# A change to a kernel

A Trainium2 kernel in raw Bass. Each change is traced through the code before it is run; then its result is given, and at the end why.

## The inputs

From the reference program:

~~~python
kernel_name = 'mk_xattn_ffn_d1_seqx_r2_1e09b0'
~~~

The reference program's inputs, by name, type and shape:

~~~text
x: float32 [32, 512, 512]
ctx_1024: float32 [32, 512, 512]
L0_xattn_igate_w: float32 [8, 1536]
L0_xattn_igate_b: float32 [8]
L0_xattn_fgate_w: float32 [8, 1536]
L0_xattn_fgate_b: float32 [8]
L0_xattn_out_w: float32 [512]
L0_ffn_attn_mask: bool [2048, 2048]
L0_ffn_Wg: float32 [512, 16]
L0_ffn_Wq: float32 [16, 512, 64]
L0_ffn_bq: float32 [16, 64]
L0_ffn_Wkv: float32 [16, 512, 128]
L0_ffn_bkv: float32 [16, 128]
L0_ffn_Wo: float32 [16, 64, 512]
L0_ffn_bo: float32 [512]
L0_ffn_ln_g: float32 [512]
L0_ffn_ln_b: float32 [512]
~~~

## The kernel

This version passes the check below. Parts that the changes do not touch are left out, as marked.

~~~python
from contextlib import ExitStack
import concourse.bass as bass
from concourse import mybir
ALU = mybir.AluOpType
ACT = mybir.ActivationFunctionType
AX = mybir.AxisListType
F32 = mybir.dt.float32
BF16 = mybir.dt.bfloat16
P = 128
MASKED = -1.0e30
LOWEST = -3.0e38
LN_EPS = 1e-5
DEN_EPS = 1e-6
class Rings:
    def __init__(self, steps, chunks):
        self.steps, self.chunks = steps, chunks
        self.transposed, self.small = {}, {}
        for g in steps:
            for kind, G in (("ctx", g + 8), ("hat", g + 8), ("x1", g - 3)):
                if 0 <= G < chunks:
                    self.transposed[kind, G] = len(self.transposed) + 1
            for slot in range(3):
                key = self.gate_key(g, slot)
                if key is not None:
                    self.small[key] = len(self.small) + 1
    def gate_key(self, g, slot):
        kind = (("gates", "columns", "logits"), ("cumsum", "g_rows", None), ("m_columns", None, None),
                ("rows", "router", None))[g % 4][slot]
        n = {"router": g // 4 - 1, "logits": g // 4 - 2}.get(kind, g // 4 + 1)
        return (kind, n) if kind and 0 <= n < self.chunks // 4 else None
def inner(G):
    return G - G // 4
def outer(G):
    return G + 1 - (G + 1) // 4
def log_at(G, kind):
    base = 3 * G - (G + 3) // 4
    if G % 4:
        return base + 1 + ("inter", 0, 1).index(kind)
    return base + 1 + kind
def after(eng, sem, value):
    if value > 0:
        eng.wait_ge(sem, value)
def recurrence_stage(nc, scope, nb, args, x1_dram, keep):
    x, ctx, consts, gate_w, gate_b, out_w, wg = args
    logits_all, rstd_all, moments = keep
    S, E = x.shape[1:]
    NC, KC, NH = S // P, E // P, 8
    DH = E // NH
    V = DH + 1
    NE = logits_all.shape[2]
    NG = 2 * NH
    GC = NG + NH
    CHUNKS = nb * NC
    AHEAD, BEHIND = 13, 5
    XR, CR, TR, HR, VR, NR = 20, 14, 9, 3, 3, 4
    steps = range(-AHEAD, CHUNKS + BEHIND)
    order = Rings(steps, CHUNKS)
    def sb(name, shape, dt=F32):
        return scope.enter_context(nc.sbuf_tensor("rec_" + name, shape, dt))
    def psum(name):
        return scope.enter_context(nc.psum_tensor("rec_" + name, [P, 4 * P], F32))
    def sem(name):
        return scope.enter_context(nc.semaphore("rec_" + name))
    xr = sb("x_ring", [P, XR, E])
    cin = sb("ctx_ring", [P, CR, E])
    xh = sb("x_hat", [P, HR, E])
    qt = sb("q_t", [P, TR, KC, P])
    kt = sb("k_t", [P, TR, KC, P])
    v1 = sb("v_one", [P, VR, NH, V])
    kw = sb("k_weighted", [P, 2, NH, DH])
    dmat = [sb(f"d{e}", [P, KC, P]) for e in range(2)]
    cmat = [sb(f"c{e}", [P, KC, P]) for e in range(2)]
    em = [sb(f"em{i}", [P, KC, P]) for i in range(2)]
    qe = [sb(f"q_inter{i}", [P, KC, P]) for i in range(2)]
    num = sb("num", [P, NR, NH, V])
    sq = sb("squares", [P, NH, DH])
    hn = [sb(f"hn{i}", [P, NH, DH]) for i in range(2)]
# ... lines 78 to 84 left out
    mask_bf = sb("mask_bf", [P, KC, P], BF16)
    sel_g = sb("sel_g", [P, 2, KC, P], BF16)
    sel_m = sb("sel_m", [P, 2, KC, P], BF16)
    sel_q = sb("sel_q", [P, 2, KC, P], BF16)
    gw_in = sb("gate_w_in", [P, 3, KC, NG])
# ... lines 90 to 97 left out
    mhalf = sb("minus_half", [P, NH])
    deps = sb("den_eps", [P, 1])
    leps = sb("ln_eps", [P, 1])
    gsb = sb("gate_rows", [P, P])
    gates = [sb(f"gates{p}", [P, NC, 32]) for p in range(2)]
    absf = sb("abs_f", [P, NC, NH])
    lnf = sb("ln_f", [P, NC, NH])
    negf = sb("neg_f", [P, NC, NH])
    logf = sb("log_f", [P, NC, NH])
    cums = sb("cums", [P, NC, NH])
    gm = sb("gm", [P, 2, NC, NH])
    rest1 = sb("rest1", [P, 2, NC, NH])
    mrow = sb("m_rows", [NH, S])
    floor = sb("floor", [NH, S])
    exarg = sb("ex_arg", [P, 2, NC, NH])
    ex = [sb(f"ex{p}", [P, 2, NC, NH]) for p in range(2)]
    rin = sb("rows_in", [P, NC, 2, 4, NH], BF16)
    rows = [sb(f"rows{p}", [P, S], BF16) for p in range(2)]
    xstat = sb("x_stat", [P, 2, 6])
    xagg = sb("x_agg", [P, 4, 2])
    xve = sb("x_ve", [P, 2])
    xrn = sb("x_rn", [P, 4, 2])
    ystat = sb("y_stat", [P, 2, 6])
    yve = sb("y_ve", [P, NC])
    dab = sb("den_abs", [P, 2, NH])
    den = sb("den", [P, 2, NH])
    dsq = sb("den_sq", [P, 2, NH])
    ssum = sb("ssum", [P, 2, NH])
    harg = sb("harg", [P, 2, NH])
    hrs = sb("hrs", [P, 2, NH])
    l_ps = psum("l_ps")
    s_ps = [psum(f"s_ps{e}") for e in range(2)]
    o_ps = [psum(f"o_ps{e}") for e in range(2)]
    u_ps = psum("u_ps")
    tp_ps = psum("tp_ps")
    sm_ps = psum("sm_ps")
    x_in = [sem(f"x_in{i}") for i in range(8)]
    c_in = [sem(f"c_in{i}") for i in range(8)]
    x1_st = [sem(f"x1_st{i}") for i in range(4)]
    const_in, setup, link_s, mean_set, means = sem("const_in"), sem("setup"), sem("setup_link"), sem("mean_set"), sem("means")
    pool_set = sem("pool_set")
    x_link, x_var, x_ve, x_pow, x_rs = sem("x_link"), sem("x_var"), sem("x_ve_done"), sem("x_pow"), sem("x_rs")
    x_hat = sem("x_hat_done")
    tp_full, tp_read = sem("tp_full"), sem("tp_read")
    sm_full, sm_read = sem("sm_full"), sem("sm_read")
    abs_done, exp_done, ln_done, logf_done = sem("abs_done"), sem("exp_done"), sem("ln_done"), sem("logf_done")
    negf_done, negm_done = sem("negf_done"), sem("negm_done")
    part0, rest0, part1, rin_done = sem("part0"), sem("rest0"), sem("part1"), sem("rin_done")
    ex_done = sem("ex_done")
    v1_done, kw_done, qe_done, dec_done = sem("v1_done"), sem("kw_done"), sem("qe_done"), sem("dec_done")
    l_full, l_read, s_full, c_done = sem("l_full"), sem("l_read"), sem("s_full"), sem("c_done")
    o_full, o_read, u_full, st_done = sem("o_full"), sem("o_read"), sem("u_full"), sem("st_done")
    dab_done, den_done, dsq_done, sq_done = sem("dab_done"), sem("den_done"), sem("dsq_done"), sem("sq_done")
    ssum_done, harg_done = sem("ssum_done"), sem("harg_done")
    hrs_done, hn_done, hw_done, x1_done = sem("hrs_done"), sem("hn_done"), sem("hw_done"), sem("x1_done")
    y_link, y_var, y_ve, y_rs = sem("y_link"), sem("y_var"), sem("y_ve_done"), sem("y_rs")
    NLOADS = 9
    def valid(G):
        return 0 <= G < CHUNKS
    def dram_tile(t, G):
        return t[G // NC, G % NC * P:(G % NC + 1) * P, :]
    def small(eng, sig, key, step=0):
        after(eng, sig, order.small[key] + step)
    block = scope.enter_context(nc.Block())
    @block.sync
    def _(sp):
        for dst, src in ((ident[:], consts[0]), (triu[:], consts[1]), (ones[:], consts[2]), (gw_in[:], gate_w),
                         (gbias[:], gate_b), (w8[:], out_w), (wr[:], wg),
                         (kt[:].rearrange("p t k s -> p (t k s)")[:, 0:16 * P], consts[4:20].rearrange("n p f -> p n f")),
                         (qt[:].rearrange("p t k s -> p (t k s)")[:, 0:5 * P], consts[20:25].rearrange("n p f -> p n f"))):
            sp.dma_start(dst, src).then_inc(const_in, 16)
        def load_x(G):
            after(sp, x_var, G - 7)
            if G >= XR:
                sp.wait_ge(x1_st[G % 4], 16 * ((G - XR) // 4 + 1))
                sp.wait_ge(y_var, G - XR + 1)
                sp.wait_ge(tp_full, order.transposed["x1", G - XR])
            sp.dma_start(xr[:, G % XR, :], dram_tile(x, G)).then_inc(x_in[G % 8], 16)
        def load_ctx(G):
            old = G - CR
            if G >= 8:
                sp.wait_ge(tp_full, order.transposed["ctx", G - 8])
            after(sp, v1_done, old + 1)
            if old >= 0:
                sp.wait_ge(kw_done, outer(old))
            sp.dma_start(cin[:, G % CR, :], dram_tile(ctx, G)).then_inc(c_in[G % 8], 16)
        def store(G):
            sp.wait_ge(x1_done, G + 1)
            after(sp, x1_st[G % 4], 16 * (G // 4))
            sp.dma_start(dram_tile(x1_dram, G), xr[:, G % XR, :]).then_inc(x1_st[G % 4], 16)
        for g in steps:
            if valid(g + 13):
                load_x(g + 13)
            if valid(g + 12):
                load_ctx(g + 12)
            if valid(g - 3):
                store(g - 3)
        for i in range(4):
            sp.wait_ge(x1_st[i], 16 * (CHUNKS // 4))
    @block.gpsimd
    def _(pool):
        nc.gpsimd.memset(mean_w[:], 1.0 / E).then_inc(mean_set, 1)
        nc.gpsimd.memset(v1[:], 1.0)
        for p in range(2):
            nc.gpsimd.memset(rows[p][:], 0.0)
        nc.gpsimd.memset(rin[:], 0.0)
        nc.gpsimd.memset(deps[:], (DH * LN_EPS) ** 0.5 * DEN_EPS)
        nc.gpsimd.memset(leps[:], LN_EPS)
        nc.gpsimd.memset(floor[:], LOWEST)
        nc.gpsimd.memset(mhalf[:], -0.5).then_inc(pool_set, 1)
        pool.wait_ge(pool_set, 1)
        pool.wait_ge(setup, 1)
        def weigh_keys(G):
            n, c = divmod(G, NC)
            pool.wait_ge(ex_done, n + 1)
            if outer(G) > 2:
                pool.wait_ge(u_full, outer(G) - 2)
            pool.wait_ge(c_in[G % 8], 16 * (G // 8 + 1))
            w = ex[n % 2][:, 0, c, :].unsqueeze(2).broadcast_to([P, NH, DH])
            nc.gpsimd.tensor_tensor(kw[:, outer(G) % 2], cin[:, G % CR, :].rearrange("p (h d) -> p h d", h=NH), w,
                                    ALU.mult).then_inc(kw_done, 1)
        def values(G):
            n, c = divmod(G, NC)
            small(pool, sm_read, ("columns", n))
            if G >= VR:
                pool.wait_ge(o_full, G - VR + 1)
                pool.wait_ge(u_full, outer(G - VR))
            pool.wait_ge(c_in[G % 8], 16 * (G // 8 + 1))
            mean = gates[n % 2][:, c, NG:GC].unsqueeze(2).broadcast_to([P, NH, DH])
            nc.gpsimd.tensor_tensor(v1[:, G % VR, :, 0:DH], cin[:, G % CR, :].rearrange("p (h d) -> p h d", h=NH), mean,
                                    ALU.subtract).then_inc(v1_done, 1)
        def input_scales(G):
            i = G % 4
            pool.wait_ge(x_ve, G // 2 + 1)
            after(pool, x_hat, G - 2)
            nc.gpsimd.tensor_tensor(xrn[:, i:i + 2, 0], xve[:], mhalf[:, 0:2], ALU.pow).then_inc(x_pow, 1)
        def head_scales(G):
            pool.wait_ge(dsq_done, G + 1)
            pool.wait_ge(ssum_done, G + 1)
            nc.gpsimd.tensor_tensor(harg[:, G % 2], dsq[:, G % 2], ssum[:, G % 2], ALU.add).then_inc(harg_done, 1)
            pool.wait_ge(harg_done, G + 1)
            after(pool, hn_done, G - 1)
            nc.gpsimd.tensor_tensor(hrs[:, G % 2], harg[:, G % 2], mhalf[:], ALU.pow).then_inc(hrs_done, 1)
        def log_forget(n):
            pool.wait_ge(ln_done, n + 1)
            pool.wait_ge(negf_done, n + 1)
            if n:
                small(pool, sm_full, ("cumsum", n - 1))
            nc.gpsimd.tensor_tensor(logf[:], negf[:], lnf[:], ALU.add).then_inc(logf_done, 1)
        def first_rest(n):
            pool.wait_ge(part0, n + 1)
            nc.gpsimd.tensor_tensor(rest1[:], gm[:], rin[:, :, :, 0, :].rearrange("p c a h -> p a c h"), ALU.subtract
                                    ).then_inc(rest0, 1)
        def second_rest(n):
            pool.wait_ge(part1, n + 1)
            nc.gpsimd.tensor_tensor(rin[:, :, :, 2, :], rest1[:].rearrange("p a c h -> p c a h"), rin[:, :, :, 1, :],
                                    ALU.subtract).then_inc(rin_done, 1)
        def out_weights(G):
            h = hn[G % 2][:].rearrange("p h d -> p (h d)")
            pool.wait_ge(hn_done, G + 1)
            nc.gpsimd.tensor_tensor(h, h, w8[:], ALU.mult).then_inc(hw_done, 1)
        def token_scales(n):
            pool.wait_ge(y_ve, n + 1)
            nc.gpsimd.tensor_tensor(rstd_all[:, :, n], yve[:], mhalf[:, 0:NC], ALU.pow).then_inc(y_rs, 1)
        for g in steps:
            n = g // 4 + 1
            if valid(g + 9) and g % 2:
                input_scales(g + 9)
            if 0 <= n < nb and g % 4 == 1:
                log_forget(n)
            if 0 <= n < nb and g % 4 == 3:
                second_rest(n)
            if valid(g + 1):
# ... lines 271 to 277 left out
            if valid(g - 4) and g % 4 == 3:
                token_scales(g // 4 - 1)
            if 0 <= n < nb and g % 4 == 2:
                first_rest(n)
        pool.wait_ge(y_rs, nb)
    @block.tensor
    def _(pe):
# ... lines 285 to 288 left out
        mm.then_inc(means, 1)
        pe.wait_ge(setup, 1)
        pe.wait_ge(pool_set, 1)
        def turn(src, key):
            after(pe, tp_read, order.transposed[key] - 1)
            for k in range(KC):
                mm = nc.tensor.transpose(tp_ps[:, k * P:(k + 1) * P], src[:, k * P:(k + 1) * P], ident[:])
            mm.then_inc(tp_full, 1)
        def turn_ctx(G):
            pe.wait_ge(c_in[G % 8], 16 * (G // 8 + 1))
            turn(cin[:, G % CR, :], ("ctx", G))
        def turn_hat(G):
            pe.wait_ge(x_hat, G + 1)
            turn(xh[:, G % HR, :], ("hat", G))
        def turn_x1(G):
            pe.wait_ge(x1_done, G + 1)
            turn(xr[:, G % XR, :], ("x1", G))
        def gate_group(key):
            kind, n = key
            small(pe, sm_read, key, -1)
            if kind == "gates":
                pe.wait_ge(tp_read, order.transposed["hat", NC * n + NC - 1])
                for j in range(2 * KC):
                    src, w, k = (kt, gk, j) if j < KC else (qt, gq, j - KC)
                    for c in range(NC):
                        mm = nc.tensor.matmul(sm_ps[32 * c:32 * c + 32, 0:P], w[:, k, :], src[:, (NC * n + c) % TR, k, :],
                                              start=(j == 0), stop=(j == 2 * KC - 1))
            elif kind == "columns":
                mm = nc.tensor.transpose(sm_ps[:, 0:P], gsb[:], ident[:])
            elif kind == "cumsum":
                pe.wait_ge(logf_done, n + 1)
                lf = logf[:].rearrange("p c h -> p (c h)")
                nc.tensor.matmul(sm_ps[:, 0:NC * NH], triu[:], lf, start=True, stop=False)
                for d in range(1, NC):
                    mm = nc.tensor.matmul(sm_ps[:, d * NH:NC * NH], ones[:], lf[:, 0:(NC - d) * NH],
                                          start=False, stop=(d == NC - 1))
            elif kind == "g_rows":
                small(pe, sm_read, ("cumsum", n))
                for c in range(NC):
                    mm = nc.tensor.transpose(sm_ps[0:NH, c * P:(c + 1) * P], gm[:, 0, c, :], ident[:])
            elif kind == "m_columns":
                for c in range(NC):
                    nc.tensor.transpose(sm_ps[:, c * NH:(c + 1) * NH], mrow[:, c * P:(c + 1) * P], ident[0:NH, 0:NH])
                for c in range(NC):
                    o = (NC + c) * NH
                    mm = nc.tensor.matmul(sm_ps[:, o:o + NH], mrow[:, (c + 1) * P - 1:(c + 1) * P].broadcast_to([NH, P]),
                                          ident[0:NH, 0:NH], start=True, stop=True)
            elif kind == "rows":
                pe.wait_ge(rin_done, n + 1)
                o = sm_ps[0:64, 0:256].bitcast(BF16)
# ... lines 339 to 350 left out
        def scores(g):
            t = g % TR
            pe.wait_ge(tp_read, order.transposed["hat", g])
            after(pe, c_done, 2 * g)
            for k in range(KC):
                for e in range(2):
                    r = slice(DH * e, DH * (e + 1))
                    mm = nc.tensor.matmul(s_ps[e][:, k * P:(k + 1) * P], kt[r, t, k, :], qt[r, t, k, :],
                                          start=True, stop=True)
            mm.then_inc(s_full, 1)
        def log_inter(G):
            n, c = divmod(G, NC)
            small(pe, sm_read, ("rows", n))
            after(pe, l_read, log_at(G, "inter") - 1)
            src = rows[n % 2]
            for k in range(KC):
                o = l_ps[:, k * P:(k + 1) * P]
                nc.tensor.matmul(o, sel_q[:, 0, k, :], src[:, c * P:(c + 1) * P], start=(k == 0), stop=False)
                mm = nc.tensor.matmul(o, sel_q[:, 1, k, :], src[:, c * P - 1:c * P].broadcast_to([P, P]),
                                      start=False, stop=(k == KC - 1))
            mm.then_inc(l_full, 1)
        def log_decay(G, e):
            n, c = divmod(G, NC)
            small(pe, sm_read, ("rows", n))
            after(pe, l_read, log_at(G, e) - 1)
            cols = rows[n % 2][:, c * P:(c + 1) * P]
            nc.tensor.matmul(l_ps[:], ident_bf[:], mask_bf[:].rearrange("p k s -> p (k s)"), start=True, stop=False)
            nc.tensor.matmul(l_ps[:], cols, sel_g[:, e].rearrange("p k s -> p (k s)"), start=False, stop=False)
            for k in range(KC):
                mm = nc.tensor.matmul(l_ps[:, k * P:(k + 1) * P], sel_m[:, e, k, :], cols, start=False, stop=(k == KC - 1))
            mm.then_inc(l_full, 1)
        def products(g):
            c = g % NC
            pe.wait_ge(v1_done, g + 1)
            after(pe, o_read, 2 * g)
            if c > 0:
                pe.wait_ge(qe_done, inner(g))
                pe.wait_ge(st_done, outer(g - 1))
                for k in range(KC):
                    for s in range(0, P, DH):
                        for e in range(2):
                            r = slice(DH * e, DH * (e + 1))
                            nc.tensor.matmul(o_ps[e][s:s + DH, k * V:(k + 1) * V], qe[g % 2][r, k, s:s + DH],
                                             state[r, k, :], start=(k == 0), stop=False)
            for e in range(2):
                pe.wait_ge(c_done, 2 * g + e + 1)
                for k in range(KC):
                    for s in range(0, P, DH):
                        mm = nc.tensor.matmul(o_ps[e][s:s + DH, k * V:(k + 1) * V], cmat[e][:, k, s:s + DH],
                                              v1[:, g % VR, 2 * k + e, :], start=(c == 0),
                                              stop=(c == 0 or k == KC - 1))
            mm.then_inc(o_full, 1)
        def updates(g):
            pe.wait_ge(kw_done, outer(g))
            after(pe, st_done, outer(g) - 1)
            for k in range(KC):
                for e in range(2):
                    h = 2 * k + e
                    mm = nc.tensor.matmul(u_ps[DH * e:DH * (e + 1), k * V:(k + 1) * V], kw[:, outer(g) % 2, h, :],
                                          v1[:, g % VR, h, :], start=True, stop=True)
            mm.then_inc(u_full, 1)
        for g in steps:
# ... lines 413 to 446 left out
    def _(act):
        nc.scalar.preload_act_table_set("natural_log_exp_and_others")
        act.wait_ge(setup, 1)
        act.wait_ge(pool_set, 1)
        def put(dst, kind, G, scale=1.0):
            act.wait_ge(tp_full, order.transposed[kind, G])
            nc.scalar.activation(dst.rearrange("p k s -> p (k s)"), tp_ps[:], ACT.Copy, scale=scale).then_inc(tp_read, 1)
        def put_ctx(G):
            after(act, s_full, G - TR + 1)
            put(kt[:, G % TR], "ctx", G)
        def put_hat(G):
            after(act, s_full, G - TR + 1)
            if G - TR > 0:
                act.wait_ge(qe_done, inner(G - TR))
            put(qt[:, G % TR], "hat", G, DH ** -0.5)
        def put_x1(G):
            after(act, sm_full, order.small["router", G // NC - 1] if G >= NC else 0)
            put(yt[:, G % NC], "x1", G)
        def exponential(G, kind, dst):
            act.wait_ge(l_full, log_at(G, kind))
            nc.scalar.activation(dst[:].rearrange("p k s -> p (k s)"), l_ps[:], ACT.Exp).then_inc(l_read, 1)
        def inter_weights(G):
            if G >= 2:
                after(act, qe_done, inner(G - 2))
                after(act, dec_done, 2 * ((G - 2) // 4) + min((G - 2) % 4, 2))
            exponential(G, "inter", em[G % 2])
        def decay(g):
            after(act, st_done, outer(g - 1))
            act.wait_ge(l_read, log_at(g, "inter"))
            for k in range(KC):
                ins = nc.scalar.activation(decayed[:, k, :], state[:, k, :], ACT.Copy, scale=em[g % 2][:, k, P - 1:P])
            ins.then_inc(dec_done, 1)
        def decay_matrix(G, e):
            after(act, c_done, 2 * (G - 1) + e + 1)
            exponential(G, e, dmat[e])
        def numerators(g):
            act.wait_ge(o_full, g + 1)
            if g >= NR:
                act.wait_ge(hn_done, g - NR + 1)
            for e in range(2):
                nc.scalar.activation(num[:, g % NR].rearrange("p (k e) d -> p e k d", e=2)[:, e],
                                     o_ps[e][:, 0:KC * V].rearrange("p (k d) -> p k d", k=KC), ACT.Copy
                                     ).then_inc(o_read, 1)
        def sum_sizes(G):
            act.wait_ge(o_read, 2 * G + 2)
            after(act, den_done, G - 1)
            nc.scalar.activation(dab[:, G % 2], num[:, G % NR, :, DH], ACT.Abs).then_inc(dab_done, 1)
        def squares(G):
            act.wait_ge(o_read, 2 * G + 2)
            after(act, ssum_done, G)
            nc.scalar.activation(sq[:], num[:, G % NR, :, 0:DH], ACT.Square).then_inc(sq_done, 1)
        def denominators(G):
            act.wait_ge(den_done, G + 1)
            after(act, harg_done, G - 1)
            nc.scalar.activation(dsq[:, G % 2], den[:, G % 2], ACT.Square, bias=deps[:, 0:1], scale=(DH * LN_EPS) ** 0.5
                                 ).then_inc(dsq_done, 1)
        def input_variances(G):
            act.wait_ge(x_var, G + 2)
            after(act, x_pow, G // 2)
            nc.scalar.activation(xve[:], xagg[:, G % 4:G % 4 + 2, 1], ACT.Identity, bias=leps[:, 0:1]).then_inc(x_ve, 1)
        def token_variances(n):
            act.wait_ge(y_var, NC * (n + 1))
            after(act, y_rs, n)
            nc.scalar.activation(yve[:], moments[:, n, :, 1], ACT.Identity, bias=leps[:, 0:1]).then_inc(y_ve, 1)
        def parts(n, i):
            if i == 0:
                act.wait_ge(negm_done, n + 1)
                if n:
                    small(act, sm_full, ("rows", n - 1))
                nc.scalar.activation(rin[:, :, :, 0, :], gm[:].rearrange("p a c h -> p c a h"), ACT.Copy).then_inc(part0, 1)
            else:
                act.wait_ge(rest0, n + 1)
                nc.scalar.activation(rin[:, :, :, 1, :], rest1[:].rearrange("p a c h -> p c a h"), ACT.Copy
                                     ).then_inc(part1, 1)
        def normalise(G):
            act.wait_ge(x_rs, G // 2 + 1)
            if G >= HR:
                act.wait_ge(tp_full, order.transposed["hat", G - HR])
            nc.scalar.activation(xh[:, G % HR, :], xr[:, G % XR, :], ACT.Identity, bias=xrn[:, G % 4, 1:2],
                                 scale=xrn[:, G % 4, 0:1]).then_inc(x_hat, 1)
        def log_sigmoid(n):
            small(act, sm_read, ("columns", n))
            after(act, logf_done, n)
            nc.scalar.activation(negf[:], gates[n % 2][:, :, NH:NG], ACT.Relu, scale=-1.0).then_inc(negf_done, 1)
            nc.scalar.activation(absf[:], gates[n % 2][:, :, NH:NG], ACT.Abs).then_inc(abs_done, 1)
            act.wait_ge(abs_done, n + 1)
            nc.scalar.activation(lnf[:], absf[:], ACT.Exp, scale=-1.0).then_inc(exp_done, 1)
            act.wait_ge(exp_done, n + 1)
            nc.scalar.activation(lnf[:], lnf[:], ACT.Ln, bias=1.0).then_inc(ln_done, 1)
        def gate_weights(n):
            small(act, sm_read, ("m_columns", n))
            if n >= 2:
                act.wait_ge(den_done, NC * (n - 1))
                act.wait_ge(kw_done, 3 * (n - 1))
            nc.scalar.activation(ex[n % 2][:], exarg[:], ACT.Exp).then_inc(ex_done, 1)
        for g in steps:
            n = g // 4 + 1
            if valid(g + 8):
                put_ctx(g + 8)
            if 0 <= n < nb and g % 4 == 3:
                parts(n, 1)
            if valid(g + 1) and (g + 1) % 4:
# ... lines 549 to 570 left out
            if valid(g + 1):
                decay_matrix(g + 1, 1)
            if 0 <= n < nb and g % 4 == 0:
                log_sigmoid(n)
            if 0 <= n < nb and g % 4 == 2:
                parts(n, 0)
                gate_weights(n)
# ... lines 578 to 580 left out
    def _(dve):
        vec = nc.vector
        k = [0]
        def link(ins):
            k[0] += 1
            ins.then_inc(link_s, 1)
            dve.wait_ge(link_s, k[0])
        raw = kt[:].rearrange("p t k s -> p (t k s)")
        more = qt[:].rearrange("p t k s -> p (t k s)")
        flat2 = "p e k s -> p (e k s)"
        dve.wait_ge(const_in, 16 * NLOADS)
        vec.memset(gk[:], 0.0)
        vec.memset(wrc[:], 0.0)
        link(vec.memset(gq[:], 0.0))
        vec.tensor_tensor(gk[:, :, 0:NG], gw_in[:, 1], gw_in[:, 2], ALU.add)
        vec.tensor_copy(gk[:, :, NG:GC], more[:, 4 * P:4 * P + KC * NH].rearrange("p (k h) -> p k h", k=KC))
        vec.tensor_scalar(gq[:, :, 0:NG], gw_in[:, 0], DH ** 0.5, None, ALU.mult)
        vec.tensor_scalar(w8[:], w8[:], DH ** 0.5, None, ALU.mult)
        vec.tensor_copy(ident_bf[:], ident[:])
        vec.tensor_copy(mask_bf[:], more[:, 0:P].unsqueeze(1).broadcast_to([P, KC, P]))
        vec.tensor_copy(sel_g[:].rearrange(flat2), raw[:, 0:8 * P])
        vec.tensor_copy(sel_m[:].rearrange(flat2), raw[:, 8 * P:16 * P])
        m4 = raw[:, 8 * P:16 * P].rearrange("p (e k s) -> p e k s", e=2, k=KC)
        for e in range(2):
            o = slice(DH * e, DH * (e + 1))
            vec.tensor_copy(sel_q[:, 0, :, o], m4[:, e, :, o])
            vec.tensor_scalar(sel_q[:, 1, :, o], m4[:, e, :, o], -1.0, None, ALU.mult)
        vec.memset(state[:], 0.0)
        dve.wait_ge(means, 1)
        vec.tensor_tensor(wrc[:, :, 0:NE], wr[:], sm_ps[:, 0:NE].unsqueeze(1).broadcast_to([P, KC, NE]), ALU.subtract
                          ).then_inc(setup, 1)
        dve.wait_ge(setup, 1)
        dve.wait_ge(pool_set, 1)
        def weigh(g, e):
            dve.wait_ge(s_full, g + 1)
            dve.wait_ge(l_read, log_at(g, e))
            if g:
                dve.wait_ge(o_full, g)
            vec.tensor_tensor(cmat[e][:].rearrange("p k s -> p (k s)"), s_ps[e][:],
                              dmat[e][:].rearrange("p k s -> p (k s)"), ALU.mult).then_inc(c_done, 1)
        def inter_queries(G):
            dve.wait_ge(l_read, log_at(G, "inter"))
            if G >= 2:
                dve.wait_ge(o_full, G - 1)
            vec.tensor_tensor(qe[G % 2][:], qt[:, G % TR], em[G % 2][:], ALU.mult).then_inc(qe_done, 1)
        def advance(g):
            c = g % NC
            up = u_ps[:, 0:KC * V].rearrange("p (k d) -> p k d", k=KC)
            dve.wait_ge(u_full, outer(g))
            if c == 0:
                vec.tensor_copy(state[:], up).then_inc(st_done, 1)
            else:
                dve.wait_ge(dec_done, 2 * (g // 4) + c)
                vec.tensor_tensor(state[:], decayed[:], up, ALU.add).then_inc(st_done, 1)
        def peaks(G):
            n, c = divmod(G, NC)
            dve.wait_ge(dab_done, G + 1)
            dve.wait_ge(ex_done, n + 1)
            after(dve, dsq_done, G - 1)
            vec.tensor_tensor(den[:, G % 2], dab[:, G % 2], ex[n % 2][:, 1, c, :], ALU.max).then_inc(den_done, 1)
        def variances(G):
            dve.wait_ge(sq_done, G + 1)
            after(dve, harg_done, G - 1)
            vec.tensor_reduce(ssum[:, G % 2], sq[:], AX.X, ALU.add).then_inc(ssum_done, 1)
        def head_norm(G):
            dve.wait_ge(hrs_done, G + 1)
            after(dve, x1_done, G - 1)
            vec.tensor_tensor(hn[G % 2][:], num[:, G % NR, :, 0:DH],
                              hrs[:, G % 2].unsqueeze(2).broadcast_to([P, NH, DH]), ALU.mult).then_inc(hn_done, 1)
        def input_moments(G):
            dve.wait_ge(x_in[G % 8], 16 * (G // 8 + 1))
            if G >= 4:
                dve.wait_ge(x_rs, G // 2 - 1)
            vec.bn_stats(xstat[:, G % 2, :], xr[:, G % XR, :]).then_inc(x_link, 1)
            dve.wait_ge(x_link, G + 1)
            vec.bn_aggr(xagg[:, G % 4, :], xstat[:, G % 2, :]).then_inc(x_var, 1)
        def input_offsets(G):
            i = G % 4
            dve.wait_ge(x_pow, G // 2 + 1)
            vec.tensor_scalar(xrn[:, i, 1:2], xagg[:, i, 0:1], xrn[:, i, 0:1], -1.0, ALU.mult, ALU.mult)
            vec.tensor_scalar(xrn[:, i + 1, 1:2], xagg[:, i + 1, 0:1], xrn[:, i + 1, 0:1], -1.0, ALU.mult, ALU.mult
                              ).then_inc(x_rs, 1)
        def residual(G):
            x1 = xr[:, G % XR, :]
            dve.wait_ge(hw_done, G + 1)
            vec.tensor_tensor(x1, x1, hn[G % 2][:].rearrange("p h d -> p (h d)"), ALU.add).then_inc(x1_done, 1)
        def token_moments(G):
            dve.wait_ge(x1_done, G + 1)
            vec.bn_stats(ystat[:, G % 2, :], xr[:, G % XR, :]).then_inc(y_link, 1)
            dve.wait_ge(y_link, G + 1)
            vec.bn_aggr(moments[:, G // NC, G % NC, :], ystat[:, G % 2, :]).then_inc(y_var, 1)
        flat = "p c h -> p (c h)"
        def gate_step(key):
            kind, n = key
            p = n % 2
            small(dve, sm_full, key)
            if kind == "gates":
                vec.tensor_scalar(gsb[:], sm_ps[:, 0:P], gbias[:, 0:1], None, ALU.add).then_inc(sm_read, 1)
            elif kind == "columns":
                after(dve, v1_done, NC * (n - 1))
                vec.tensor_copy(gates[p][:].rearrange("p c g -> p (c g)"), sm_ps[:, 0:P]).then_inc(sm_read, 1)
            elif kind == "cumsum":
                vec.tensor_copy(cums[:].rearrange(flat), sm_ps[:, 0:NC * NH])
                after(dve, rest0, n)
                vec.tensor_tensor(gm[:, 0], gates[p][:, :, 0:NH], sm_ps[:, 0:NC * NH].rearrange("p (c h) -> p c h", c=NC),
                                  ALU.add).then_inc(sm_read, 1)
            elif kind == "g_rows":
                vec.tensor_tensor_scan(mrow[:], sm_ps[0:NH, :], floor[:], LOWEST, ALU.max, ALU.max
                                       ).then_inc(sm_read, 1)
            elif kind == "m_columns":
                small(dve, sm_read, ("cumsum", n))
                mcol = sm_ps[:, 0:2 * NC * NH].rearrange("p (j c h) -> p j c h", j=2, c=NC)
                after(dve, ex_done, n)
                vec.tensor_scalar(gm[:, 1], mcol[:, 0], -1.0, None, ALU.mult).then_inc(negm_done, 1)
                vec.tensor_tensor(exarg[:, 0], gm[:, 0], mcol[:, 1], ALU.subtract)
                vec.tensor_tensor(exarg[:, 1], cums[:], mcol[:, 0], ALU.subtract).then_inc(sm_read, 1)
            elif kind == "rows":
                vec.tensor_copy(rows[p][0:64, :], sm_ps[0:64, 0:256].bitcast(BF16)).then_inc(sm_read, 1)
            elif kind == "router":
                vec.tensor_copy(lsb[:], sm_ps[:, 0:P]).then_inc(sm_read, 1)
            elif kind == "logits":
                vec.tensor_copy(logits_all[:, :, :, n],
                                sm_ps[:, 0:P].rearrange("p (c h) -> p c h", c=NC)[:, :, 0:NE]).then_inc(sm_read, 1)
        for g in steps:
            if valid(g):
# ... lines 706 to 738 left out
    def __init__(self, NB, S, E, NE, DH):
        self.NB, self.S, self.E, self.NE, self.DH = NB, S, E, NE, DH
        self.TOP = NB // NE
        self.PK = NE * self.TOP
        self.G = P // NB
        self.NC = S // P
        self.T = P // self.G
        self.KC = E // P
        assert self.PK == NB and self.TOP == 2 and self.T % 8 == 0
def expert_stage(nc, scope, z, keep, x1_dram, wqkv, bqkv, wo_in, vecs, consts, tables, gather, prepared, vall, att):
# ... lines 749 to 752 left out
    W3, DH, KC, NE, NC, NB = 3 * z.DH, z.DH, z.KC, z.NE, z.NC, z.NB
    UNITS, RING, EARLY = NE * NC, 6, 6
    K = 4 * NE
    NI = NB + 1 + NC
    def sb(name, shape, dt=F32):
        return scope.enter_context(nc.sbuf_tensor("exp_" + name, shape, dt))
    def psum(name):
        return scope.enter_context(nc.psum_tensor("exp_" + name, [P, 4 * P], F32))
    def sem(name):
        return scope.enter_context(nc.semaphore("exp_" + name))
# ... lines 763 to 809 left out
        def weights(g):
            sp.dma_start(w[:, 4 * g:4 * g + 4], wqkv[:, 4 * g:4 * g + 4]).then_inc(w_in[g], 16)
# ... lines 812 to 830 left out
        def fetch(m):
            c, h = divmod(m, NE)
            if h == 0:
                pool.wait_ge(rowid_done, c + 1)
            if m >= RING:
                pool.wait_ge(transposed, m - RING + 1)
            for i in range(2):
                nc.gpsimd.indirect_dma_start(
                    xg[m % RING][:, i, :], None, x1_rows,
                    bass.IndirectOffsetOnAxis(ap=rowid[:, c, h, i:i + 1], axis=0)).then_inc(rows_in[m % RING], 16)
        def products(m):
            pool.wait_ge(q_read, m + 1)
            if m >= 4:
                pool.wait_ge(att_done, m - 3)
            q = qk[m % 4][:, :, 0:DH].unsqueeze(2).broadcast_to([P, 2, 2, DH])
            k = qk[m % 4][:, :, DH:2 * DH].unsqueeze(1).broadcast_to([P, 2, 2, DH])
            nc.gpsimd.tensor_tensor(prod[m % 4][:].rearrange("p (i j) d -> p i j d", i=2), q, k, ALU.mult
                                    ).then_inc(prod_done, 1)
# ... lines 849 to 856 left out
        def weight_means(h):
            pe.wait_ge(w_in[h // 4], 16)
            if h >= 2:
                pe.wait_ge(mean_read, h - 1)
            for k in range(KC):
                mm = nc.tensor.matmul(m_ps[h % 2][:, 0:W3], mean[:], w[:, h, k, :], start=(k == 0), stop=(k == KC - 1))
            mm.then_inc(mean_full, 1)
        def transposes(m):
            pe.wait_ge(rows_in[m % RING], 32 * (m // RING + 1))
            if m >= 2:
                pe.wait_ge(evicted, 2 * (m - 1))
            for i in range(2):
                for k in range(KC):
                    mm = nc.tensor.transpose(t_ps[m % 2][i][:, k * P:(k + 1) * P], xg[m % RING][:, i, k * P:(k + 1) * P],
                                             ident[:])
            mm.then_inc(transposed, 1)
        def projections(m):
            c, h = divmod(m, NE)
            pe.wait_ge(evicted, 2 * (m + 1))
            pe.wait_ge(centred, h + 1)
            if m >= 2:
                pe.wait_ge(q_read, m - 1)
            for i in range(2):
                for k in range(KC):
                    mm = nc.tensor.matmul(q_ps[m % 2][:, i * W3:(i + 1) * W3], gt[m % 2][:, i, k, :], w[:, h, k, :],
                                          start=(k == 0), stop=(k == KC - 1))
            mm.then_inc(q_full, 1)
        at = ident[:].rearrange("p (b j t) -> p b j t", j=4, t=4)
        def by_row(where, table):
            for c in range(NC):
                for j in range(4):
                    mm = nc.tensor.matmul(m_ps[0][32 * j:32 * j + 32, P * where + 32 * c:P * where + 32 * c + 32],
                                          table(c),
                                          at[:, :, j], start=True, stop=True)
            return mm
# ... lines 892 to 922 left out
        def router_exp(c):
            act.wait_ge(shifted, c + 1)
            nc.scalar.activation(probs_all[:, c], probs_all[:, c], ACT.Exp).then_inc(exp_done, 1)
        def copy_means(h):
            act.wait_ge(mean_full, h + 1)
            nc.scalar.activation(wm[:, h, :], m_ps[h % 2][:, 0:W3], ACT.Copy).then_inc(mean_read, 1)
        def evict(m):
            act.wait_ge(transposed, m + 1)
            if m >= 2:
                act.wait_ge(q_full, m - 1)
            for i in range(2):
                nc.scalar.activation(gt[m % 2][:, i].rearrange("p k s -> p (k s)"), t_ps[m % 2][i][:], ACT.Copy
                                     ).then_inc(evicted, 1)
# ... lines 936 to 958 left out
    def _(dve):
        vec = nc.vector
        n = [0]
        def link(ins):
            n[0] += 1
            ins.then_inc(link_s, 1)
            dve.wait_ge(link_s, n[0])
        full = [P, NE, NB]
        iota = iotab[:, 0:NB].unsqueeze(1).broadcast_to(full)
        base = iotab[:, NB:NB + 1]
        def matches(src, value):
            link(vec.tensor_tensor(eq[:], src, value[:].unsqueeze(2).broadcast_to(full), ALU.is_equal))
        def numbered():
            link(vec.tensor_tensor(eq[:], eq[:], iota, ALU.mult))
# ... lines 973 to 1018 left out
        def centre(h):
            dve.wait_ge(mean_read, h + 1)
            vec.tensor_tensor(w[:, h], w[:, h], wm[:, h].unsqueeze(1).broadcast_to([P, KC, W3]), ALU.subtract
                              ).then_inc(centred, 1)
        def read(m):
            c, h = divmod(m, NE)
            dve.wait_ge(q_full, m + 1)
            if m >= 4:
                dve.wait_ge(prod_done, m - 3)
            for i in range(2):
                rs = rsel[:, c, h, i:i + 1]
                vec.scalar_tensor_tensor(vall[:, c, h, i, :], q_ps[m % 2][:, i * W3 + 2 * DH:(i + 1) * W3], rs,
                                         bias[:, h, 2 * DH:], ALU.mult, ALU.add)
                ins = vec.scalar_tensor_tensor(qk[m % 4][:, i, :], q_ps[m % 2][:, i * W3:i * W3 + 2 * DH], rs,
                                               bias[:, h, 0:2 * DH], ALU.mult, ALU.add)
            ins.then_inc(q_read, 1)
        def logits(m):
            c, h = divmod(m, NE)
            dve.wait_ge(prod_done, m + 1)
            vec.tensor_reduce(att[:, c, 4 * h:4 * h + 4], prod[m % 4][:], AX.X, ALU.add).then_inc(att_done, 1)
# ... lines 1039 to 1086 left out
def output_stage(nc, scope, z, x1_dram, out, prepared, scatter_tables, vall, att, spare):
    colv, sgs, epsv, tokid, ident, centres = scatter_tables
    wo, lg, lb, bo = prepared
    DH, E, NE, NC, NB, KC = z.DH, z.E, z.NE, z.NC, z.NB, z.KC
    HP = NE // 2
    POS = 64
    PIECES = 2 * KC * z.S // POS
    TILES = z.S // 4
    HALVES = TILES // 4
    XR, ZR, LEAD, BEHIND = 5, 8, 18, 6
    def sb(name, shape, dt=F32):
        return scope.enter_context(nc.sbuf_tensor("out_" + name, shape, dt))
    def psum(name):
        return scope.enter_context(nc.psum_tensor("out_" + name, [P, 4 * P], F32))
    def sem(name):
        return scope.enter_context(nc.semaphore("out_" + name))
# ... lines 1103 to 1137 left out
        def load(H):
            r = H % XR
            if H >= XR:
                sp.wait_ge(o_st[r], 64 * (H // XR))
            elif H == XR - 1:
                sp.wait_ge(av_done, 4)
            for j in range(4):
                sp.dma_start(xt[r][j * NB:(j + 1) * NB], x_view[H, j]).then_inc(x_in[r], 16)
# ... lines 1146 to 1195 left out
    def sums_ahead(T):
        return 4 + sum(1 for t in range(max(T - 2, 0)) if t % 32 in (0, 4, 8, 12) and t // 32 + 1 < NC)
    def projected(u):
        return z_ps if u < 8 and u % 2 else p_ps
    @block.scalar
    def _(act):
        nc.scalar.activation(g_ps[:], lg[:], ACT.Copy).then_inc(gain_set, 1)
        def put_sums(k):
            c, n = divmod(k, 4)
            q, i = divmod(n, 2)
            act.wait_ge(at_full, k + 1)
            if c >= 2:
                act.wait_ge(p_full, 16 * (c - 1))
            nc.scalar.activation(avt[c % 2][:, 4 * q:4 * q + 4, i, :], r_ps[:].rearrange("p (h b) -> p h b", h=4), ACT.Copy
                                 ).then_inc(at_read, 1)
        def put_projection(u):
            S, piece = divmod(u, 8)
            g, k = divmod(piece, KC)
            act.wait_ge(p_full, u + 1)
            if S >= 2:
                act.wait_ge(r_full, 16 * (S - 1))
            for e in range(2):
                nc.scalar.activation(
                    aot[S % 2][:, k].rearrange("p b (h e i) -> p b h e i", e=2, i=2)[:, :, 4 * g:4 * g + 4, e, :],
                    projected(u)[e][:].rearrange("p (h i b) -> p b h i", i=2, b=POS), ACT.Identity,
                    bias=bo[:, k:k + 1]).then_inc(p_read, 1)
        def put_rows(T):
            act.wait_ge(r_full, T + 1)
            if T >= 4:
                act.wait_ge(z_full, T - 3)
            nc.scalar.activation(ao[T % 4], r_ps[:], ACT.Copy, scale=sgs[:, T:T + 1]).then_inc(r_read, 1)
        def mark(T, part):
            H, q = divmod(T, 4)
            i = 4 * (H // 2) + q
            if part == 0:
                after(act, odd_done, i)
                nc.scalar.activation(dist[:], tokid[:], ACT.Abs, bias=colv[:, T:T + 1], scale=-1.0).then_inc(dist_done, 1)
            else:
                act.wait_ge(dist_done, i + 1)
                after(act, z_full, T - 7)
                nc.scalar.activation(odd_hot[:, q, :], dist[:], ACT.Relu, bias=1.0, scale=-1.0).then_inc(odd_done, 1)
        def square(T):
            H, q = divmod(T, 4)
            act.wait_ge(z_read, T + 1)
            act.wait_ge(square_done, T)
            if H >= 3:
                act.wait_ge(ve_done, H - 2)
            nc.scalar.activation(dump[:], zt[T % ZR][:], ACT.Square, scale=E ** -0.5,
                                 accum_out=var[(H + 1) % 3][:, q:q + 1]).then_inc(square_done, 1)
        for n in range(4):
            put_sums(n)
        for T in range(-LEAD, TILES + 1):
# ... lines 1248 to 1256 left out
            U = T + 7 - (T + 3) % 8 + q
# ... lines 1258 to 1260 left out
    def _(pe):
        def sums_by_head(k):
            pe.wait_ge(av_done, k + 1)
            after(pe, at_read, k)
            c, n = divmod(k, 4)
            after(pe, r_read, 32 * (c - 1) + 4 * n + 3 if c else 0)
            for m in range(4):
                by_tile = r_ps[:, m * P:(m + 1) * P].rearrange("p (b t j) -> p b j t", t=4, j=4)
                mm = nc.tensor.transpose(by_tile,
                                         av[k % 2][:, 2 * m:2 * m + 2, :].rearrange("p h d -> p (h d)"), ident[:])
            mm.then_inc(at_full, 1)
        def project(u):
# ... lines 1273 to 1287 left out
            mm.then_inc(p_full, 1)
        def rows(T):
            S, t = divmod(T, 16)
            pe.wait_ge(p_read, 16 * S + 8)
            pe.wait_ge(first_read, 8)
            after(pe, r_read, T)
            pe.wait_ge(at_read, sums_ahead(T))
            for k in range(KC):
                mm = nc.tensor.transpose(r_ps[:, P * k:P * k + P],
                                         aot[S % 2][:, k, 4 * t:4 * t + 4, :].rearrange("p b h -> p (b h)"), ident[:])
            mm.then_inc(r_full, 1)
        def scatter(T):
            pe.wait_ge(r_read, T + 1)
            H, q = divmod(T, 4)
            if H % 2:
                pe.wait_ge(odd_done, 4 * (H // 2) + q + 1)
            else:
                pe.wait_ge(even_done, H // 2 + 1)
            hot = odd_hot if H % 2 else even_hot
            after(pe, z_read, T - 1)
            nc.tensor.matmul(z_ps[T % 2][:], hot[:, q, :], ao[T % 4], start=True, stop=True).then_inc(z_full, 1)
# ... lines 1309 to 1321 left out
        vec = nc.vector
# ... lines 1323 to 1336 left out
        def put_projection(u):
            g, k = divmod(u, KC)
            dve.wait_ge(p_full, u + 1)
            for e in range(2):
                vec.tensor_scalar(
                    aot[0][:, k].rearrange("p b (h e i) -> p b h e i", e=2, i=2)[:, :, 4 * g:4 * g + 4, e, :],
                    projected(u)[e][:].rearrange("p (h i b) -> p b h i", i=2, b=POS), bo[:, k:k + 1], None, ALU.add
                    ).then_inc(first_read, 1)
        def mark(H):
            full = [P, 4, P]
            if H >= 2:
                dve.wait_ge(z_full, 4 * (H - 1))
            vec.tensor_tensor(even_hot[:], tokid[:].unsqueeze(1).broadcast_to(full),
                              colv[:, 4 * H:4 * H + 4].unsqueeze(2).broadcast_to(full), ALU.is_equal).then_inc(even_done, 1)
        def add(T):
            H, q = divmod(T, 4)
            if q == 0:
                dve.wait_ge(x_in[H % XR], 64 * (H // XR + 1))
            after(dve, zg_done, T - ZR + 1)
            after(dve, square_done, T - ZR + 1)
            dve.wait_ge(z_full, T + 1)
            vec.scalar_tensor_tensor(zt[T % ZR][:], xt[H % XR][:, q, :], centres[:, T:T + 1], z_ps[T % 2][:],
                                     ALU.subtract, ALU.add).then_inc(z_read, 1)
        def scale(T):
            dve.wait_ge(z_read, T + 1)
            after(dve, out_done, T - 1)
            vec.tensor_tensor(zg_ps[T % 2][:], zt[T % ZR][:], g_ps[:], ALU.mult).then_inc(zg_done, 1)
        def finish(T):
            H, q = divmod(T, 4)
            x1 = xt[H % XR][:, q, :]
            dve.wait_ge(rs_done, H + 1)
            dve.wait_ge(xb_done, T + 1)
            dve.wait_ge(zg_done, T + 1)
            vec.scalar_tensor_tensor(x1, zg_ps[T % 2][:], rs[(H + 1) % 3][:, q:q + 1], x1, ALU.mult, ALU.add
                                     ).then_inc(out_done, 1)
# ... lines 1372 to 1386 left out
def program(nc, x, ctx, consts, gate_w, gate_b, out_w, wg, wqkv, bqkv, wo_in, vecs, out, x1_dram):
    NB, S, E = x.shape
    NE = wqkv.shape[1]
    z = Shapes(NB, S, E, NE, wqkv.shape[3] // 3)
    with ExitStack() as kept:
        def sb(name, shape, dt=F32):
            return kept.enter_context(nc.sbuf_tensor(name, shape, dt))
# ... lines 1394 to 1401 left out
        with ExitStack() as scope:
            gather = (scope.enter_context(nc.sbuf_tensor("rowid", [P, z.NC, NE, 2], mybir.dt.uint32)),
                      scope.enter_context(nc.sbuf_tensor("rsel", [P, z.NC, NE, 2], F32)))
# ... lines 1405 to 1430 left out
def gate_layout(igate_w, fgate_w):
    import numpy as np
    w = np.concatenate([igate_w, fgate_w], 0)
    return np.ascontiguousarray(w.reshape(16, 3, 4, 128).transpose(3, 1, 2, 0))
def gate_bias_layout(igate_b, fgate_b):
    import numpy as np
    b = np.concatenate([igate_b, fgate_b, np.zeros(16, igate_b.dtype)])
    return np.ascontiguousarray(np.tile(b, 4).reshape(128, 1))
def kernel(**inputs):
# ... lines 1440 to 1443 left out
    rows = lambda v: np.ascontiguousarray(np.broadcast_to(v, (P,) + v.shape))
    wg, wq, wkv, wo = a["L0_ffn_Wg"], a["L0_ffn_Wq"], a["L0_ffn_Wkv"], a["L0_ffn_Wo"]
    E, NE = wg.shape
    DH = wq.shape[2]
# ... lines 1448 to 1462 left out
    aps = [nc.dram_tensor(k, v.shape, F32, kind="ExternalInput").ap() for k, v in arrays.items()]
    shape = arrays["in_x"].shape
    out = nc.dram_tensor("out", shape, F32, kind="ExternalOutput").ap()
    x1_dram = nc.dram_tensor("x1_scratch", shape, F32, kind="Internal").ap()
# ... lines 1467 to 1469 left out
~~~

## The check

Each version is built for the chip and then run in the instruction-level simulator with its race detector on. The run must end, and the outputs must be finite and agree with the reference within bounds. A version can fail by a data race, a semaphore race, a deadlock, NaN or inf, wrong values, a read of memory that it has not written, or a refusal by the build. The simulator fills memory that was never written with NaN and refuses most reads of bytes that still belong to an earlier tile.

## Change 1, to the kernel above

~~~diff
--- before.py
+++ after.py
@@ -52,7 +52,7 @@
     GC = NG + NH
     CHUNKS = nb * NC
     AHEAD, BEHIND = 13, 5
-    XR, CR, TR, HR, VR, NR = 20, 14, 9, 3, 3, 4
+    XR, CR, TR, HR, VR, NR = 17, 12, 9, 3, 3, 4
     steps = range(-AHEAD, CHUNKS + BEHIND)
     order = Rings(steps, CHUNKS)
     def sb(name, shape, dt=F32):
@@ -113,6 +113,8 @@
     ex = [sb(f"ex{p}", [P, 2, NC, NH]) for p in range(2)]
     rin = sb("rows_in", [P, NC, 2, 4, NH], BF16)
     rows = [sb(f"rows{p}", [P, S], BF16) for p in range(2)]
+    key_rows = sb("key_rows", [P, NH, S - P], BF16)
+    query_rows = sb("query_rows", [P, NH, S - P], BF16)
     xstat = sb("x_stat", [P, 2, 6])
     xagg = sb("x_agg", [P, 4, 2])
     xve = sb("x_ve", [P, 2])
@@ -136,6 +138,7 @@
     x1_st = [sem(f"x1_st{i}") for i in range(4)]
     const_in, setup, link_s, mean_set, means = sem("const_in"), sem("setup"), sem("setup_link"), sem("mean_set"), sem("means")
     pool_set = sem("pool_set")
+    spread_in = [sem(f"spread_in{p}") for p in range(2)]
     x_link, x_var, x_ve, x_pow, x_rs = sem("x_link"), sem("x_var"), sem("x_ve_done"), sem("x_pow"), sem("x_rs")
     x_hat = sem("x_hat_done")
     tp_full, tp_read = sem("tp_full"), sem("tp_read")
@@ -181,6 +184,13 @@
             if old >= 0:
                 sp.wait_ge(kw_done, outer(old))
             sp.dma_start(cin[:, G % CR, :], dram_tile(ctx, G)).then_inc(c_in[G % 8], 16)
+        def spread_rows(n):
+            small(sp, sm_read, ("rows", n))
+            if n >= 2:
+                sp.wait_ge(l_full, log_at(NC * (n - 2) + NC - 1, 1))
+            o, src = DH * (n % 2), rows[n % 2]
+            sp.dma_start(key_rows[o:o + 4], src[0:32, P:S]).then_inc(spread_in[n % 2], 16)
+            sp.dma_start(query_rows[o + 4:o + 8], src[32:64, P:S]).then_inc(spread_in[n % 2], 16)
         def store(G):
             sp.wait_ge(x1_done, G + 1)
             after(sp, x1_st[G % 4], 16 * (G // 4))
@@ -190,6 +200,8 @@
                 load_x(g + 13)
             if valid(g + 12):
                 load_ctx(g + 12)
+            if 0 <= g // 4 + 1 < nb and g % 4 == 3:
+                spread_rows(g // 4 + 1)
             if valid(g - 3):
                 store(g - 3)
         for i in range(4):
@@ -201,6 +213,10 @@
         for p in range(2):
             nc.gpsimd.memset(rows[p][:], 0.0)
         nc.gpsimd.memset(rin[:], 0.0)
+        for t in (key_rows, query_rows):
+            nc.gpsimd.memset(t[:], 0.0)
+            for p in range(2):
+                nc.gpsimd.memset(t[DH * p:DH * p + 8], 1.0)
         nc.gpsimd.memset(deps[:], (DH * LN_EPS) ** 0.5 * DEN_EPS)
         nc.gpsimd.memset(leps[:], LN_EPS)
         nc.gpsimd.memset(floor[:], LOWEST)
@@ -375,9 +391,17 @@
             after(pe, l_read, log_at(G, e) - 1)
             cols = rows[n % 2][:, c * P:(c + 1) * P]
             nc.tensor.matmul(l_ps[:], ident_bf[:], mask_bf[:].rearrange("p k s -> p (k s)"), start=True, stop=False)
-            nc.tensor.matmul(l_ps[:], cols, sel_g[:, e].rearrange("p k s -> p (k s)"), start=False, stop=False)
-            for k in range(KC):
-                mm = nc.tensor.matmul(l_ps[:, k * P:(k + 1) * P], sel_m[:, e, k, :], cols, start=False, stop=(k == KC - 1))
+            if c == 0:
+                nc.tensor.matmul(l_ps[:], cols, sel_g[:, e].rearrange("p k s -> p (k s)"), start=False, stop=False)
+                for k in range(KC):
+                    mm = nc.tensor.matmul(l_ps[:, k * P:(k + 1) * P], sel_m[:, e, k, :], cols, start=False,
+                                          stop=(k == KC - 1))
+            else:
+                pe.wait_ge(spread_in[n % 2], 32 * (n // 2 + 1))
+                r, s = slice(DH * (n % 2), DH * (n % 2 + 1)), slice((c - 1) * P, c * P)
+                for k in range(KC):
+                    mm = nc.tensor.matmul(l_ps[:, k * P:(k + 1) * P], key_rows[r, 2 * k + e, s], query_rows[r, 2 * k + e, s],
+                                          start=False, stop=(k == KC - 1))
             mm.then_inc(l_full, 1)
         def products(g):
             c = g % NC
~~~

### Trace

1. Hunks in order.
 a. `XR, CR` go from 20, 14 to 17, 12: `xr` and `cin` slots, and every `G - XR`, `G % XR`, `G - CR`.
 b. New SBUF `key_rows`, `query_rows`, each [128, 8, 384] BF16.
 c. New semaphores `spread_in[0..1]`.
 d. New `spread_rows(n)` on SP: two DMAs out of `rows[n % 2]`, partitions 0:32 and 32:64.
 e. Its call at `g % 4 == 3`, after the loads and before `store(g - 3)`.
 f. Pool memsets of the two buffers: 0 everywhere, then 1 on partitions 0:8 and 64:72.
 g. `log_decay`: chunks with c > 0 use four 64-row matmuls on the new buffers in place of `sel_g`/`sel_m`.

2. Space. `xr` loses 3 × 2048 B and `cin` 2 × 2048 B, 10240 B per partition. The new buffers take 2 × 8 × 384 × 2 = 12288 B. Growth is 2048 B. Several allocations are left out, so no total can be formed; the growth is small.

3. Does the x ring still wait on the right store? `store(G)` increments `x1_st[G % 4]`. `load_x(G)` waits on `x1_st[G % 4]` for `16 * ((G - XR) // 4 + 1)`, meaning the store of chunk G − XR. With XR = 20, (G − 20) % 4 equals G % 4, so the index named the right semaphore. With XR = 17, chunk G − 17 increments `x1_st[(G - 1) % 4]`, a different one.
 Trips: for G = 0..16, `G >= XR` is false and no such wait is made. G = 17 is loaded at step g = 4. The wait is `x1_st[1]` ≥ 16 × (0 // 4 + 1) = 16. The first increment of `x1_st[1]` comes from `store(1)`, since stores 0, 4, 8 go to `x1_st[0]`.

4. When is `store(1)` issued? The SP loop runs `load_x(g + 13)`, `load_ctx(g + 12)`, the spread, then `store(g - 3)`. `store(1)` belongs to g = 4, after `load_x(17)` in the same trip. SP has one instruction stream, so the wait stands before the only DMA that can satisfy it. No other engine's printed code increments `x1_st`. By step 4 only `store(0)` (g = 3) has been issued.
 In the passing code, G = 20 came at g = 7 and waited on `x1_st[0]` ≥ 16, met by `store(0)` at g = 3. So 17 breaks a pairing that 20 kept.

5. Is G = 17 reached? `CHUNKS = nb * NC`. The `/ 4` in `gate_key` and `log_at` goes with NC = 4. `Shapes` asserts `self.TOP == 2`, with NB = 2 × NE, and weights come in groups of four experts, so NE is at least 4 and NB at least 8. Part of `program` is left out, but `Shapes` takes NB from `x.shape`, and 32 or more chunks follow if the stage gets them all. `valid(17)` holds.

6. Do the other engines hang with SP? Chunk 17 is never loaded, so `input_moments(17)` waits for `x_in[1]` ≥ 48 while only chunks 1 and 9 gave 32. DVE stops there, and the rest follow. This does not depend on timing.

7. Does the smaller context ring hold? `load_ctx(G)` at g = G − 12 waits for `v1_done` ≥ G − 11 and `kw_done` ≥ `outer(G - 12)`. At G = 12, g = 0: `v1_done` ≥ 1 and `kw_done` ≥ 1, both for chunk 0, whose ctx load came at g = −12. `c_in[G % 8]` is guarded by `tp_full` of chunk G − 8, unchanged. Pool's calls are left out in part, but nothing printed makes chunk 0's values need chunk 12.

8. Are the spread DMAs laid out right? Source partition p = 8t + h, from `rin` ordered (a, t, h); destination [4, 8, 384] flattens to the same (t, h, s) order. The passing `kt` load also joins a 2-D and a 3-D pattern. Dim 0 is the partition on both sides. Partitions o..o+3 of `key_rows` hold the g parts against ones in `query_rows`; o+4..o+7 hold ones against the −m parts. Part 3 is the zero from `memset(rin[:], 0.0)`. The product gives g(key) − m(query), head 2k + e, as in `scores`. Column `(c - 1) * P` matches the source starting at P. The values hold.

9. Is the new read of `rows` ordered? `small(sp, sm_read, ("rows", n))` follows DVE's write. For the overwrite by batch n + 2, PE has passed `spread_in[n % 2]` ≥ 32 × (n // 2 + 1) at chunk 4n + 1, long before it gives `sm_full` for those rows. Overwriting `key_rows` waits for `l_full` at `log_at(4(n - 2) + 3, 1)`; for n = 2 that is 8 + 1 + 2 = 11, and 2 + 3 × 3 = 11 matmul groups make up batch 0. Both DMAs must land in full before 32 is reached, so sharing the semaphore is sound.

10. PSUM. The mask matmul has `start=True` over the whole bank and all partitions; the 64-row matmuls accumulate with start False. Operands start at partition 0 or 64, both bf16 in SBUF. Legal.

11. Are the memsets a race? Pool writes `t[:]` to 0 and then `t[0:8]` and `t[64:72]` to 1 with no wait between. The Trainium skill's GPSIMD page says consecutive Pool instructions are not a barrier between cores, but core k serves partitions 16k to 16k+15 of every instruction and starts the next after its own share. Partitions 0:8 are core 0's and 64:72 are core 4's in both writes, so the final bytes are ordered on the chip. A strict detector might still flag the pair: `square` does wait on its own `square_done` before rewriting `dump`. This stays open as a possible earlier failure. The reader on PE waits for `pool_set`, set by the last memset.

12. Weighing. The certain fault on every schedule is SP's wait at `load_x(17)`, satisfied only by a `store(1)` that stands behind it. The unwaited double memset is the only candidate that would be met sooner, and it depends on how the detector treats one engine's ordered writes. The arithmetic and guards of the new path close. The forecast is a hang in the first stage, at step g = 4 of the SP loop.

Verdict before the run: it deadlocks (chance of passing: 3 in 100).

### Result

The version failed with a data race.

~~~text
RaceCondition: Single-core race (core 0)
WRITE(rec_key_rows) without proper synchronization with prior op WRITE(rec_key_rows) which is Pool instruction #10, but this WRITE is only synchronized with Pool instructions through #4.
Prior Instruction I-1639 :  PL Memset out=[dt.bfloat16@rec_key_rows_set:[[3072, 128], [1, 3072]]] mode=Const constant=0 
Current Instruction I-1640 :  PL Memset out=[dt.bfloat16@rec_key_rows_set:[[3072, 8], [1, 3072]]] mode=Const constant=16256 
~~~

## Trying a fix

Step 11 left this pair open: `I-1639` zeroes all 128 partitions of `rec_key_rows`; `I-1640` writes 16256, bf16 1.0, to 8. Pool #10 is unwaited; synchronization reaches #4. `query_rows` repeats the slip. A completion wait is needed. Step 3's `x1_st` index also needs mending.

~~~diff
--- before.py
+++ after.py
@@ -140,4 +140,5 @@
     pool_set = sem("pool_set")
     spread_in = [sem(f"spread_in{p}") for p in range(2)]
+    spread_set = sem("spread_set")
     x_link, x_var, x_ve, x_pow, x_rs = sem("x_link"), sem("x_var"), sem("x_ve_done"), sem("x_pow"), sem("x_rs")
     x_hat = sem("x_hat_done")
@@ -173,5 +174,5 @@
             after(sp, x_var, G - 7)
             if G >= XR:
-                sp.wait_ge(x1_st[G % 4], 16 * ((G - XR) // 4 + 1))
+                sp.wait_ge(x1_st[(G - XR) % 4], 16 * ((G - XR) // 4 + 1))
                 sp.wait_ge(y_var, G - XR + 1)
                 sp.wait_ge(tp_full, order.transposed["x1", G - XR])
@@ -215,5 +216,7 @@
         nc.gpsimd.memset(rin[:], 0.0)
         for t in (key_rows, query_rows):
-            nc.gpsimd.memset(t[:], 0.0)
+            nc.gpsimd.memset(t[:], 0.0).then_inc(spread_set, 1)
+        pool.wait_ge(spread_set, 2)
+        for t in (key_rows, query_rows):
             for p in range(2):
                 nc.gpsimd.memset(t[DH * p:DH * p + 8], 1.0)
~~~

Both zero memsets must complete before any ones memset, and `pool_set` still follows them all. `load_x(17)` now waits for `x1_st[0]` at 16, supplied by `store(0)` one SP step earlier; each later load names the store one step back. One semaphore is added and no SBUF. The remaining risk is a fault in the spread DMAs or 64-row matmuls, never run so far, or a left-out line tied to the old ring sizes. A pass is likely. Chance of passing: 83 in 100.

The patched version failed with a data race.

~~~text
RaceCondition: Serialization hazard (Pool instruction with Q7 core 0 writing SBUF partitions 64-79 then Pool instruction with Q7 core 4 writing SBUF partitions 64-79): the earlier instruction is Pool instruction #15 and engine Pool is only synchronized with Pool instructions through #11 when the current instruction issues; two Q7 cores both reading, or both writing, the same 16 SBUF partitions at the same time can corrupt data and hang the Pool engine (seen on trn2 hardware). Make the Pool engine wait for the earlier instruction's completion before it issues the current one.
Earlier instruction:
I-1645 :  PL Memset out=[dt.bfloat16@rec_query_rows_set+196608:[[3072, 8], [1, 3072]]] mode=Const constant=16256 
Current instruction:
I-1646 :  PL Memset out=[dt.float32@rec_den_eps_set:[[1, 128], [1, 1]]] mode=Const constant=853102432 
~~~

### A second try, on top of the first

The first fault is gone: the run passed the zero-then-one pair, and a hazard behind it shows. Pool counts Q7 cores from the operand's start partition, so `I-1645`, the ones memset of `query_rows[64:72]`, runs on core 0. `I-1646`, the memset of `deps`, starts at partition 0, and its core 4 serves 64 to 79. Pool #11 is the zero memset of `query_rows` waited for by `spread_set` at 2; the four ones memsets are #12 to #15, so #15 is unwaited. The lines `nc.gpsimd.memset(t[DH * p:DH * p + 8], 1.0)` of the change set this off, and step 11's core 4 for 64:72 was wrong. #13, on `key_rows`, leaves the same hazard. Pool has to wait for #13 and #15 before `deps`; one wait after the loops covers both buffers.

~~~diff
--- before.py
+++ after.py
@@ -220,5 +220,6 @@
         for t in (key_rows, query_rows):
             for p in range(2):
-                nc.gpsimd.memset(t[DH * p:DH * p + 8], 1.0)
+                nc.gpsimd.memset(t[DH * p:DH * p + 8], 1.0).then_inc(spread_set, 1)
+        pool.wait_ge(spread_set, 6)
         nc.gpsimd.memset(deps[:], (DH * LN_EPS) ** 0.5 * DEN_EPS)
         nc.gpsimd.memset(leps[:], LN_EPS)
~~~

Two zero memsets and four ones memsets give exactly 6, so the wait is met and every 128-partition memset after it issues with core 0 finished on 64 to 79. Between #12 and #15 only core 0 works. No space or semaphore is added. The ring index, the spread DMAs and the matmuls have still not been reached by a run, which is the remaining risk; their counts close on the printed code, so a pass is likely. Chance of passing: 84 in 100.

The patched version passed the check.

The run confirms the two Pool waits and the `x1_st` index together; no run tested the index hunk alone, so the hang it mends was never shown, and the patched version was not run on a chip. The patch cures both Pool faults and keeps the whole change. It gives up some overlap of Pool's cores during setup, at the waits for 2 and 6. The printed code shows no other place to mend.

## Why change 1 failed

For the checker, a second write of the same bytes by Pool needs a completion wait or an explicit drain even though one engine issues both. On the chip, the pair for `t[0:8]`, which the first message names on `key_rows`, is ordered, since core 0 writes those partitions both times. For `t[64:72]` core 4 writes the zeros and core 0 the ones, so the zeros may land last. Before the change, the printed setup memsets wrote separate buffers, each from partition 0.

The trace in hindsight. Step 11 reached the first pair and left it open, and step 12 then ranked the hang first. It said "64:72 are core 4's in both writes", assuming that cores go by absolute partition. Counting from the operand's start would have shown both the unordered zeros and ones and the later clash with the memset of `deps`. Step 12 was therefore also wrong to call the double memset "the only candidate that would be met sooner", and to rest it on how the detector treats ordered writes alone.

It also left open whether program order is enough for the checker. The printed code suggested that it is not: DVE wraps `link(vec.memset(gq[:], 0.0))` in a wait before writing inside `gk` and `gq`, and `square` waits on its own `square_done` before rewriting `dump`. The memsets stand in Pool's setup, ahead of any wait on `x_ve`, while the hang needs SP's trip g = 4, so a race there is met first.

The hang of steps 3 to 6 recounts correctly: `load_x(17)` waits on `x1_st[1]`, and `store(1)` comes later in the same trip. No run shows it. The patched version does not have it, since it waits on `x1_st[(G - XR) % 4]`.

To carry over. When a setup adds a full Pool memset followed by partial ones over the same bytes, look for a semaphore wait between them, and count the cores from each operand's start partition. Then check each nearby Pool instruction in which another core serves the same 16 partitions, even on another buffer. Place such a setup fault ahead of any hang inside the main loop.
